# A change to a kernel

A Trainium2 kernel in raw Bass. Each change is traced through the code before it is run; then its result is given, and at the end why.

## The inputs

From the reference program:

~~~python
kernel_name = 'mk_gnn_resnorm_d1_gnn_r8_579c97'
_drawn_inputs = setup_inputs
def setup_inputs(seed: int=0):
    np.random.seed(seed)
    _w = jnp.asarray
    def _rec_inputs():
        import jax
        import jax.numpy as jnp
        _gk = jax.random.key(seed)
        x = -0.0001006 + 1 * jax.random.normal(jax.random.fold_in(_gk, 1), (6250, 96), jnp.float32)
        _s = jax.random.randint(jax.random.fold_in(_gk, 2), (50000,), 0, 6250, jnp.int32)
        _d = jax.random.randint(jax.random.fold_in(_gk, 3), (50000,), 0, 6250, jnp.int32)
        _loop = jnp.arange(6250, dtype=jnp.int32)
        src = jnp.concatenate([_s, _d, _loop])
        dst = jnp.concatenate([_d, _s, _loop])
        _o = jnp.argsort(dst, stable=True)
        src = src[_o]
        dst = dst[_o]
        return (x, src, dst)
    x, src, dst = _rec_inputs()
    def _L0_gnn_setup():
        import jax, jax.numpy as jnp
        import numpy as np
        N_NODES = 6250
        N_EDGES = 100000
        D_MODEL = 96
        HEADS = 4
        key = jax.random.key(seed)
        ks = jax.random.split(key, 6)
        scale = 1.0 / np.sqrt(D_MODEL)
        return {'embeds': jax.random.normal(ks[0], (N_NODES, D_MODEL), dtype=jnp.float32), 'qW': jax.random.normal(ks[1], (D_MODEL, D_MODEL), dtype=jnp.float32) * scale, 'kW': jax.random.normal(ks[2], (D_MODEL, D_MODEL), dtype=jnp.float32) * scale, 'vW': jax.random.normal(ks[3], (D_MODEL, D_MODEL), dtype=jnp.float32) * scale, 'rows': jax.random.randint(ks[4], (N_EDGES,), 0, N_NODES, dtype=jnp.int32), 'cols': jax.random.randint(ks[5], (N_EDGES,), 0, N_NODES, dtype=jnp.int32)}
    _L0_gnn_all = _L0_gnn_setup()
    _L0_gnn_in = {k: v for k, v in _L0_gnn_all.items() if k in ('qW', 'kW', 'vW')}
    del _L0_gnn_all
    return {'x': x, 'src': src, 'dst': dst, 'L0_gnn_qW': _L0_gnn_in['qW'], 'L0_gnn_kW': _L0_gnn_in['kW'], 'L0_gnn_vW': _L0_gnn_in['vW']}
def setup_inputs(seed=0):
    import zlib
    import numpy as np
    out = dict(_drawn_inputs(seed))
    spreads = {}
    factors = {}
    for name, (base, spread) in spreads.items():
        noise = np.random.default_rng([zlib.crc32(name.encode()), seed]).standard_normal(out[name].shape)
        drawn = base * np.exp(spread * noise) if base else spread * noise
        out[name] = jnp.asarray(drawn.astype(out[name].dtype))
    for name, factor in factors.items():
        out[name] = (out[name] * factor).astype(out[name].dtype)
    return out
~~~

## The kernel

This version passes the check below. Parts that the changes do not touch are left out, as marked.

~~~python
import concourse.bass as bass
from concourse import mybir
from contextlib import ExitStack
def gnn(nc, x, src, dst, qW, kW, vW, out):
    f32, i32, u16 = mybir.dt.float32, mybir.dt.int32, mybir.dt.uint16
    f16, bf16 = mybir.dt.float16, mybir.dt.bfloat16
    ALU = mybir.AluOpType
    ACT = mybir.ActivationFunctionType
    AX = mybir.AxisListType
    P = 128
    N, D = x.shape
    E = src.shape[0]
    HEADS = 4
    DH = D // HEADS
    NB = (N + P - 1) // P
# ... lines 16 to 18 left out
    RW = D + HEADS
    U = 5
    R = 8
# ... lines 22 to 30 stand in the diff
    TS, GT, left = [], [], 0
    for g, c in enumerate(GC):
        held = EP * c + left
# ... lines 34 to 40 left out
    GW = [t + XC for t in GT[:-1]] + GT[-1:]
    NCH = -(-max(TS) // P)
    IW = P * NCH + 1
    assert XC <= min(GT) and max(GW) <= 3 * P and NCH <= 4
    H = SU
    GK = [c // H for c in GC]
    ROUNDS = [[(k, min(k + 10, K)) for k in range(0, K, 10)] for K in GK]
# ... lines 48 to 50 left out
    V0 = [c // SU for c in C0]
    B0 = [sum(GT[:g]) // U for g in range(G + 1)]
    T0 = [b * U for b in B0]
    NT, NBT = T0[G], B0[G]
    CMAX, TMAX = max(GC), max(TS)
    assert TMAX + 1 <= 512 and P * TMAX < 1 << 16 and IW >= max(GW)
    PC = 7
# ... lines 58 to 115 stand in the diff
        def sb(name, shape, dt):
            return ctx.enter_context(nc.sbuf_tensor(name, shape, dt))
        def pb(name, shape, dt):
            return ctx.enter_context(nc.psum_tensor(name, shape, dt))
        def sem(name):
            return ctx.enter_context(nc.semaphore(name))
        iota_i = sb("iota_i", [P, IW], i32)
        iota_f = sb("iota_f", [P, IW], f32)
        iota_s = sb("iota_s", [P, P, SU], f16)
# ... lines 125 to 127 left out
        part_f = sb("part_f", [P, 1], f32)
        ident_f = sb("ident_f", [P, P], f32)
        iota_t = sb("iota_t", [P, P, U], bf16)
        ident_bf = sb("ident_bf", [P, P], bf16)
        tri_h = sb("tri_h", [P, P], f16)
        ones_h = sb("ones_h", [P, P], f16)
        last_p = sb("last_p", [P, 1], f32)
        weigh_h = sb("weigh_h", [P, P], f16)
        rows_f = sb("rows_f", [P, 4], f32)
        times_f = sb("times_f", [P, 4], f32)
        plus_f = sb("plus_f", [P, 4], f32)
# ... lines 139 to 142 left out
        acc = sb("acc", [P, NB, RW], f32)
# ... lines 144 to 173 left out
        after = sb("after", [NB, IW], f16)
# ... lines 175 to 204 left out
        oneh = sb("oneh", [P, 2, U, P], f32)
        T1 = TS[0] + 1
        iota_d = oneh[:, :, :, :].rearrange("p i u n -> p (i u n)").bitcast(f16)[:, 0:T1 * KD]
        iota_d = iota_d.rearrange("p (t c) -> p t c", c=KD)
# ... lines 209 to 213 left out
        wv = sb("wv", [P, 2, U, RW], f32)
        den = sb("den", [P, NB, HEADS], f32)
        stats = sb("stats", [P, NB, 6], f32)
        both = sb("both", [P, NB], f32)
# ... lines 218 to 220 left out
        inv = sb("inv", [P, NB], f32)
        shift = sb("shift", [P, NB], f32)
# ... lines 223 to 228 left out
              for i in range(2)]
        def end_bufs(memory, first):
            return [memory[:, i * CH:(i + 1) * CH].rearrange("p (b d) -> p b d", d=D)
# ... lines 232 to 238 stand in the diff
        ps_q = [pb(f"ps_q{i}", [P, 512], f32) for i in range(2)]
        ps_r = [pb(f"ps_r{i}", [P, 512], f32) for i in range(2)]
        ps_p = ps_r + ps_t
        s_x = [sem(f"s_x{i}") for i in range(4)]
        s_xe = [sem(f"s_xe{i}") for i in range(NPC)]
        s_two = sem("s_two")
        s_xl = sem("s_xl")
        s_w = sem("s_w")
        s_src = [sem("s_src0"), sem("s_src1")]
# ... lines 248 to 253 stand in the diff
        s_prj = sem("s_prj")
        s_prjc = sem("s_prjc")
        s_kvst = [sem(f"s_kvst{i}") for i in range(3)]
# ... lines 257 to 292 left out
        s_res = sem("s_res")
        s_acc = sem("s_acc")
        s_den = sem("s_den")
        s_div = sem("s_div")
        s_var = sem("s_var")
        s_std = sem("s_std")
        s_inv = sem("s_inv")
# ... lines 300 to 305 stand in the diff
            if not (isinstance(v, int) and v <= 0):
                eng.wait_ge(s, v)
        def follow(eng, tiles, unit, pieces):
            for what in PLAN:
                if what[0] == "piece":
                    if what[1] in pieces:
                        pieces[what[1]](what[2])
                elif what[0] == "sort":
# ... lines 314 to 333 stand in the diff
            a = min(v1, v0 + 2)
            b = a + max(0, v1 - 1 - a) // 2 * 2
            for v in range(v0, a):
# ... lines 337 to 343 left out
        def there(n):
            return not isinstance(n, int) or 0 <= n < NBT
        def blocks_of(engine, n):
            return nc.values_load_multi_w_load_instructions(
                blk_s[0:1, bass.ds(n * U, U)], engines=[engine], min_val=0, max_val=NB - 1,
                skip_runtime_bounds_check_because="clamped when the table is made")[1]
        block = ctx.enter_context(nc.Block())
        @block.sync
        def _(sp):
# ... lines 353 to 362 left out
            sp.dma_start(src_i[:, GC[0]:EC], src_rows[:, GC[0]:EC]).then_inc(s_src[1], 16)
            sp.dma_start(dst_i[:, :], dst.rearrange("(p c) -> p c", c=EC)).then_inc(s_dst, 16)
            for i in (2, 3):
                load_x(i, xc[:, i], s_x[i])
            sp.wait_ge(s_xpad, 1)
            sp.dma_start(xlast[0:LASTB, :], x[(NB - 1) * P:N, :]).then_inc(s_xl, 16)
            kv_rows = kv_dram.rearrange("(i b p) d -> i p b d", p=P, b=PC)
            for i in range(NPC):
                if i + 4 < NPC:
                    sp.wait_ge(s_xt, 2 * i + 2)
                    load_x(i + 4, xc[:, i % 4], s_x[i % 4])
                sp.wait_ge(s_prjc, PC * (i + 1))
                sp.dma_start(kv_rows[i], stg[:, i % 3, :, D:3 * D]).then_inc(s_kvst[i % 3], 16)
            sp.wait_ge(s_bin, V0[G])
# ... lines 377 to 388 stand in the diff
            sp.wait_ge(s_out, 16 * (NPC + 1))
        @block.gpsimd
        def _(pool):
            nc.gpsimd.iota(iota_i[:, :], [[1, IW]], base=0, channel_multiplier=0).then_inc(s_iota, 1)
# ... lines 393 to 398 stand in the diff
                nc.gpsimd.tensor_copy(qt[:, i * PC:(i + 1) * PC, :], stg[:, i % 3, :, 0:D]).then_inc(s_qi, 1)
            for i in range(NPC):
                copy_q(i)
            pool.wait_ge(s_prj, NB)
            nc.gpsimd.memset(acc[:, :, :], 0.0).then_inc(s_acc0, 1)
            for i in range(3):
                pool.wait_ge(s_kvst[i], 16 * ((NPC - i + 2) // 3))
            pool.wait_ge(s_qi, NPC)
            for g in range(G):
                pool.wait_ge(s_sorted, g + 1)
                for n in range(B0[g], B0[g + 1]):
                    nm = n % R
                    wait(pool, s_wv, n - R + 1)
                    wait(pool, s_res, n - Y + 1)
                    pool.sem_inc(s_past, 1)
                    for u in range(U):
                        nc.gpsimd.indirect_dma_start(
                            kv[:, nm, u, :], None, kv_dram,
                            bass.IndirectOffsetOnAxis(ap=dst_s[:, n * U + u:n * U + u + 1], axis=0)
                        ).then_inc(s_kv[nm], 16)
# ... lines 419 to 424 stand in the diff
        @block.tensor
        def _(pe):
            def transpose_x(i):
                pe.wait_ge(s_x[i % 4], 16 * (i // 4 + 1))
                if i == 0:
                    pe.wait_ge(s_const, 1)
                if i == NPC - 1:
                    pe.wait_ge(s_xl, 16)
                for h, (a, b) in enumerate(((0, 4), (4, PC))):
                    wait(pe, s_xtc, 2 * i + h - 1)
                    for j in range(a, b):
                        xb = xlast[:, :] if i * PC + j == NB - 1 else xc[:, i % 4, j, :]
# ... lines 437 to 444 stand in the diff
                    b = i * PC + j
                    if j == 0 or j == 4:
# ... lines 447 to 449 left out
                    wait(pe, s_prjc, b - 3)
                    nc.tensor.matmul(ps_p[b % 4][:, 0:3 * D], xT[i % 2][:, j, :], w_all[:, :],
                                     start=True, stop=True).then_inc(s_prj, 1)
            def tally(g, r):
                C, K = GC[g], GK[g]
                marks = steps_m[0:EP, 0:NB * C].rearrange("p (b c) -> p b c", b=NB)
                a, b = ROUNDS[g][r]
                ps = (ps_a, ps_b)[r % 2]
                if r == 0:
                    pe.wait_ge(s_mark, g + 1)
                    wait(pe, s_sorted, g)
                if r >= 2:
                    pe.wait_ge(s_tev, TV0[g] + r - 1)
                for j in range(H):
                    last = nc.tensor.matmul(ps[0:EP, 0:NB * (b - a)], ident_h[0:EP, 0:EP],
                                            marks[:, :, j * K + a:j * K + b], start=j == 0, stop=j == H - 1)
                last.then_inc(s_tally, 1)
            def count(g):
# ... lines 468 to 471 left out
            def table(g):
# ... lines 473 to 482 left out
            def turn(g):
# ... lines 484 to 486 left out
                for i, ps in enumerate((ps_a, ps_b)):
                    for k in range(NCH):
                        to = ps[:, k * P:(k + 1) * P]
# ... lines 490 to 495 left out
            def pick(g):
                pe.wait_ge(s_turned, g + 1)
                w, parts = GW[g], [(k, min(P, TS[g] - k * P)) for k in range(-(-TS[g] // P))]
# ... lines 499 to 509 left out
            def unit(g, v, vm):
                w = TS[g] + 1
                first = isinstance(v, int) and v == V0[g]
                last = isinstance(v, int) and v == V0[g + 1] - 1
                if first:
                    pe.wait_ge(s_blk, g + 1)
                pe.wait_ge(s_lhs, v + 1)
                pe.wait_ge(s_theta, v + 1)
                for j in range(SU):
                    for ps, lhs in ((ps_a, lhs_a), (ps_b, lhs_b)):
                        steps = theta_d[:, vm, :, j] if g == 0 and j < KD else theta[:, vm, j, 0:w]
                        mm = nc.tensor.matmul(ps[:, 0:w], lhs[:, vm, :, j], steps,
                                              start=first and j == 0, stop=last and j == SU - 1)
                mm.then_inc(s_bin, 1)
            def tiles(m, mm, sorts):
                n, nm = m + 1, (mm + 1) % R
                if there(n):
                    blks = blocks_of(mybir.EngineType.PE, n)
                    if isinstance(n, int) and n == 0:
                        pe.wait_ge(s_qi, NPC)
                    pe.wait_ge(s_oneT, n + 1)
                    wait(pe, s_prod, n - 1)
                    for u in range(U):
                        last = nc.tensor.matmul(ps_q[nm % 2][:, u * D:(u + 1) * D],
                                                onehT[:, nm % 2, u * P:(u + 1) * P],
                                                qt[:, bass.ds(blks[u], 1), :].rearrange("p a d -> p (a d)"),
                                                start=True, stop=True)
                    last.then_inc(s_q, 1)
                n, nm = m - 1, (mm - 1) % R
                if there(n):
                    pe.wait_ge(s_wv, n + 1)
                    pe.wait_ge(s_onf, n + 1)
                    wait(pe, s_acc, U * (n - 1))
# ... lines 543 to 549 stand in the diff
                    wait(pe, s_oneT, n - 1)
                    for u in range(U):
# ... lines 552 to 563 stand in the diff
                    wait(act, s_prj, (i - 2) * PC + b)
# ... lines 565 to 572 stand in the diff
                    act.wait_ge(s_qi, i - 2)
                    act.wait_ge(s_kvst[i % 3], 16 * (i // 3))
                for j in range(PC):
                    b = i * PC + j
                    act.wait_ge(s_prj, b + 1)
                    nc.scalar.activation(stg[:, i % 3, j, :], ps_p[b % 4][:, 0:3 * D],
                                         ACT.Copy).then_inc(s_prjc, 1)
            def unit(g, v, vm, halves=(0, 1)):
                if isinstance(v, int) and v == V0[g]:
                    act.wait_ge(s_pos, g + 1)
                if 0 in halves:
                    wait(act, s_bin, v - 1)
                    act.sem_inc(s_past, 1)
                w = TS[g] + 1
                for j in range(KD if g == 0 else 0, SU):
                    if j * 2 // SU in halves:
                        last = nc.scalar.activation(theta[:, vm, j, 0:w], iota_f[0:EP, 0:w], ACT.Sign, scale=-1.0,
                                                    bias=pos_t[:, bass.ds(v * SU + j, 1)])
                if 1 in halves:
                    last.then_inc(s_theta, 1)
            def tally(g, r):
                K = GK[g]
                a, b = ROUNDS[g][r]
                if r == 0:
                    wait(act, s_pos, g)
                act.wait_ge(s_tally, TV0[g] + r + 1)
                kst = kst_m[:, 0:NB * (K + 2)].rearrange("p (b k) -> p b k", b=NB)
                nc.scalar.activation(kst[:, :, 2 + a:2 + b],
                                     (ps_a, ps_b)[r % 2][0:EP, 0:NB * (b - a)].rearrange("p (b k) -> p b k", b=NB),
                                     ACT.Copy).then_inc(s_tev, 1)
            def differ(g):
                w = TS[g] + 1
                act.wait_ge(s_bin, V0[g + 1])
                wait(act, s_sorted, g)
                nc.scalar.activation(cum_a[:, 0:w], ps_a[:, 0:w], ACT.Copy).then_inc(s_cum, 1)
                nc.scalar.activation(cum_b[:, 0:w], ps_b[:, 0:w], ACT.Copy).then_inc(s_cum, 1)
            def turn(g):
                act.wait_ge(s_turn, g + 1)
                wait(act, s_pick, g)
                for i, ps in enumerate((ps_a, ps_b)):
                    last = nc.scalar.activation(turned[:, i, :, :],
                                                ps[:, 0:P * NCH].rearrange("p (k n) -> p k n", n=P), ACT.Copy)
# ... lines 615 to 621 stand in the diff
                    nc.scalar.activation(wv[:, nm % 2, :, D:RW],
                                         clipped[:, nm % 2, :].rearrange("p (u h) -> p u h", h=HEADS),
                                         ACT.Exp).then_inc(s_exp, 1)
                n, nm = m + 2, (mm + 2) % R
                if there(n):
                    wait(act, s_q, n - 1)
                    act.wait_ge(s_ot, n + 1)
                    nc.scalar.activation(onehT[:, nm % 2, :], ps_t[nm % 2][:, 0:U * P // 2].bitcast(bf16),
                                         ACT.Copy).then_inc(s_oneT, 1)
                n, nm = m + 1, (mm + 1) % R
                if there(n):
                    wait(act, s_res, n - 1)
                    act.wait_ge(s_one, n + 1)
# ... lines 635 to 650 stand in the diff
                    last.then_inc(s_y, 1)
        @block.vector
        def _(dve):
            own = [0]
            def link(ins):
                own[0] += 1
# ... lines 657 to 673 stand in the diff
                return (C, steps_m[0:EP, 0:NB * C].rearrange("p (b c) -> p b c", b=NB),
                        place_m[:, 0:14 * C].rearrange("p (b c) -> p b c", c=C),
# ... lines 676 to 704 left out
            def pair(g, i):
                C, K = GC[g], GK[g]
                if i == 0:
                    link(nc.vector.tensor_scalar(rank_u[:, 0:K], bin_u[:, 0:K], 0.0, None, ALU.mult))
                for d in range(1 + 3 * i, 4 + 3 * i):
                    to = rank_u if d == 1 else same_u
                    link(nc.vector.tensor_tensor(to[:, d * K:C], bin_u[:, d * K:C], bin_u[:, 0:C - d * K],
                                                 ALU.is_equal))
# ... lines 713 to 733 stand in the diff
                dve.wait_ge(s_pre, g + 1)
                tend, start = ends[:, 0, :], ends[:, 1, :]
# ... lines 736 to 756 left out
            def bounds(g):
# ... lines 758 to 768 left out
                link(nc.vector.tensor_tensor(diag[:, :, :], ends[:, :, :],
                                             ident_f[:, 0:NB].unsqueeze(1).to_broadcast([P, 4, NB]), ALU.mult))
                link(nc.vector.tensor_reduce(end_p[:, :], diag[:, :, :], axis=AX.X, op=ALU.add))
                upto = end_p[0:NB, 2:3]
# ... lines 773 to 778 stand in the diff
                nc.vector.tensor_scalar(wafter[:, 0:GW[g]], iota_f[0:NB, 0:GW[g]], upto, None,
                                        ALU.is_ge).then_inc(s_after, 1)
            def table(g):
                dve.wait_ge(s_tab, g + 1)
                to = ps_a[:, 480:480 + 2 * NCH].rearrange("p (k i) -> p k i", i=2)
# ... lines 784 to 798 left out
            def choose(g):
# ... lines 800 to 808 left out
            def base(g, i):
                K = GK[g]
# ... lines 811 to 816 left out
            def select(g, i):
                C, steps, pl, _, kb = group_views(g)
                K, n = GK[g], NB // 7
                bs = slice(n * i, n * (i + 1))
                to = pl[:, 0:n, :] if i == 0 else pl[:, n:2 * n, :]
# ... lines 822 to 826 left out
            def tree(g):
                C, _, pl, _, _ = group_views(g)
                for n, h in ((7, 3), (4, 2), (2, 1)):
                    link(nc.vector.tensor_tensor(pl[:, 0:h, :], pl[:, 0:h, :], pl[:, n - h:n, :], ALU.add))
            def own_position(g):
                C, _, pl, _, _ = group_views(g)
# ... lines 833 to 838 left out
                if g == 0:
                    link(nc.vector.tensor_scalar(pos_h[:, :], t, 0.5, None, ALU.add))
# ... lines 841 to 846 stand in the diff
                    return a[:, cols].unsqueeze(1).to_broadcast([EP, P, SU])
                if g == 0:
                    nc.vector.tensor_tensor(theta_d[:, vm, :, :], iota_d[0:EP, :, :],
                                            pos_h[:, cols].unsqueeze(1).to_broadcast([EP, T1, SU])[:, :, 0:KD],
                                            ALU.is_le)
                wait(dve, s_lhs, v - 1)
                nc.vector.tensor_tensor(lhs_1[:, vm, :, :], iota_s[0:EP, :, :], spread(pos_p),
                                        ALU.is_equal).then_inc(s_one_lhs, 1)
                between(0)
                dve.wait_ge(s_one_lhs, v + 1)
                nc.vector.tensor_tensor(lhs_a[:, vm, :, :], lhs_1[:, vm, :, :], spread(pay_a), ALU.mult)
                between(1)
                nc.vector.tensor_tensor(lhs_b[:, vm, :, :], lhs_1[:, vm, :, :], spread(pay_b),
                                        ALU.mult).then_inc(s_lhs, 1)
            def differ(g):
                T = TS[g]
# ... lines 863 to 869 left out
            def pick(g):
                T, t0 = GT[g], T0[g]
                to = loc_s[:, t0:t0 + T]
# ... lines 873 to 877 left out
                at = iota_i[:, 0:T]
# ... lines 879 to 883 left out
                nc.vector.tensor_tensor(dst_s[:, t0:t0 + T], a, pad, ALU.add).then_inc(s_sorted, 1)
# ... lines 885 to 893 left out
            coming = {}
            def tiles(m, mm, sorts):
                def add_up(u):
# ... lines 897 to 902 stand in the diff
                def build():
                    n, nm = m + 2, (mm + 2) % R
                    if there(n):
                        wait(dve, s_ot, n - 3)
                        wait(dve, s_onf, n - 3)
                        nc.vector.tensor_tensor(ohb[:, nm % 4, :, :], iota_t[:, :, :],
                                                loc_s[:, bass.ds(n * U, U)].unsqueeze(1).to_broadcast([P, P, U]),
                                                ALU.is_equal).then_inc(s_one, 1)
                def multiply():
                    n, nm = m, mm
                    if there(n):
                        dve.wait_ge(s_kv[nm], (n - nm) * (16 * U // R) + 16 * U)
                        dve.wait_ge(s_q, n + 1)
                        nc.vector.tensor_tensor(prod[:, nm % 2, :].rearrange("p (u d) -> p u d", u=U),
                                                ps_q[nm % 2][:, 0:U * D].rearrange("p (u d) -> p u d", u=U),
                                                kv[:, nm, :, 0:D], ALU.mult).then_inc(s_prod, 1)
                def weigh():
                    n, nm = m - 1, (mm - 1) % R
                    if there(n):
                        dve.wait_ge(s_exp, n + 1)
                        nc.vector.tensor_tensor(
                            wv[:, nm % 2, :, 0:D].rearrange("p u (h d) -> p u h d", h=HEADS),
                            kv[:, nm, :, D:2 * D].rearrange("p u (h d) -> p u h d", h=HEADS),
                            wv[:, nm % 2, :, D:RW].unsqueeze(3).to_broadcast([P, U, HEADS, DH]),
                            ALU.mult).then_inc(s_wv, 1)
                def reduce():
                    n, nm = m, mm
                    if there(n):
                        dve.wait_ge(s_prod, n + 1)
                        nc.vector.tensor_reduce(score[:, nm % 2, :],
                                                prod[:, nm % 2, :].rearrange("p (h d) -> p h d", d=DH),
                                                axis=AX.X, op=ALU.add).then_inc(s_score, 1)
                def clip():
                    n, nm = m, mm
                    if there(n):
                        dve.wait_ge(s_score, n + 1)
                        nc.vector.tensor_scalar(clipped[:, nm % 2, :], score[:, nm % 2, :], -10.0, 10.0,
# ... lines 940 to 956 stand in the diff
                    return
                if isinstance(m, int) and m == NBT - 2:
# ... lines 959 to 961 left out
                if there(m - 2):
                    blks = blocks_of(mybir.EngineType.DVE, m - 2)
                    dve.wait_ge(s_res, m - 2 + 1)
                add_up(0)
                reduce()
                add_up(1)
                build()
# ... lines 969 to 975 stand in the diff
            follow(dve, tiles, unit, {"count": count, "table": table, "own": own_position, "pay": pay,
                                      "bounds": bounds, "choose": choose, "differ": differ, "pick": pick,
# ... lines 978 to 981 left out
            dve.wait_ge(s_acc, NT)
# ... lines 983 to 985 left out
            def total(i):
# ... lines 987 to 995 left out
                last.then_inc(s_two, 1)
                dve.wait_ge(s_two, i + 1)
                for n in range(i * PC, (i + 1) * PC):
# ... lines 999 to 1006 stand in the diff
                nc.vector.tensor_scalar(var[:, a:b], var[:, a:b], 1.0 / D, 1e-5, ALU.mult, ALU.add)
                link(nc.vector.scalar_tensor_tensor(apart[:, a:b], apart[:, a:b], 0.25, apart[:, a:b],
# ... lines 1009 to 1032 stand in the diff
    import numpy as _np
    import concourse.bacc as _bacc
    from concourse import mybir as _mybir
# ... lines 1036 to 1038 left out
    for name in _INS:
        a = _np.ascontiguousarray(inputs[name])
        arrays[f"in_{name}_dram"] = a
        args.append(nc.dram_tensor(f"in_{name}_dram", a.shape, _mybir.dt.from_np(a.dtype), kind="ExternalInput").ap())
    for i, (shape, dtype) in enumerate(_OUTS):
        dt = _mybir.dt.from_np(_np.dtype(dtype))
        args.append(nc.dram_tensor(f"out_{i}_dram", shape, dt, kind="ExternalOutput").ap())
# ... lines 1046 to 1049 left out
~~~

## The check

Each version is built for the chip and then run in the instruction-level simulator with its race detector on. The run must end, and the outputs must be finite and agree with the reference within bounds. A version can fail by a data race, a semaphore race, a deadlock, NaN or inf, wrong values, a read of memory that it has not written, or a refusal by the build. The simulator fills memory that was never written with NaN and refuses most reads of bytes that still belong to an earlier tile.

## Change 1, to the kernel above

~~~diff
--- before.py
+++ after.py
@@ -22,9 +22,9 @@
     SU = 10
     KD = 4
     L = 2
-    LS = 4
+    LS = (3, 4, 4, 4)
     Y = 6
-    GC = [180, 150, 170, 190, 160]
+    GC = [140, 110, 140, 190, 270]
     G = len(GC)
     assert sum(GC) == EC and all(c % SU == 0 for c in GC)
     PAD = NB * (P - 1)
@@ -58,58 +58,55 @@
     NPC = NB // PC
     assert NPC * PC == NB
     PLAN = []
-    def plan_iters(m, count):
-        end = m + count
-        looped = min(max(m, R), end)
-        reps = max(0, min(end, NBT - L) - looped) // R
-        PLAN.append(("iters", m, 0, [None] * (looped - m)))
-        PLAN.append(("loop", looped, reps, 0, 0, (0,) * R))
-        PLAN.append(("iters", looped + reps * R, 0, [None] * (end - looped - reps * R)))
-        return end
-    def plan_woven(m, g):
-        v, end = V0[g], V0[g + 1]
-        n = max(2, R - m)
-        PLAN.append(("iters", m, g, list(range(v, min(v + n, end + 1)))))
-        m, v = m + min(n, end + 1 - v), v + min(n, end + 1 - v)
-        reps = max(0, end - v) // R
-        PLAN.append(("loop", m, reps, g, v, (1,) * R))
-        m, v = m + reps * R, v + reps * R
-        PLAN.append(("iters", m, g, list(range(v, end + 1))))
-        return m + end + 1 - v
+    def plan_iters(m, count, units=()):
+        units = list(units) + [()] * (count - len(units))
+        PLAN.append(("iters", m, 0, units))
+        return m + count
+    def plan_last(m):
+        looped = max(m, R)
+        PLAN.append(("iters", m, 0, [()] * (looped - m)))
+        reps = max(0, NBT - L - looped) // R
+        PLAN.append(("loop", looped, reps))
+        PLAN.append(("iters", looped + reps * R, 0, [()] * (NBT + 2 - looped - reps * R)))
+    def shares(count, parts):
+        return [count * k // parts for k in range(parts + 1)]
     def plan():
         def rank(g):
             return ([f"mark{i}" for i in range(4)] + [f"tally{r}" for r in range(len(ROUNDS[g]))]
                     + ["pay", "pair0", "pair1", "pair2", "count", "base0", "base1", "bounds"]
                     + [f"sel{i}" for i in range(7)] + ["table", "tree", "own"])
-        project_after = {f"tally{len(ROUNDS[0]) - 1}": (0,), "count": (1,), "base0": (2, 3), "sel0": (4,), "table": (5, 6)}
+        project_after = {"mark3": ("lift",), f"tally{len(ROUNDS[0]) - 1}": (0,), "count": (1,), "base1": (2,),
+                         "table": (3, 4, 5, 6)}
         for name in rank(0):
             PLAN.append(("piece", name, 0))
             for i in project_after.get(name, ()):
-                PLAN.append(("piece", "project", i))
+                PLAN.append(("piece", "lift", 0) if i == "lift" else ("piece", "project", i))
         PLAN.append(("sort", 0, V0[0], V0[0] + 2))
         PLAN.append(("piece", "choose", 0))
         PLAN.append(("sort", 0, V0[0] + 2, V0[1]))
         for name in ("differ", "turn", "pick"):
             PLAN.append(("piece", name, 0))
         m = -L
-        for g in range(G - 1):
-            end = B0[g + 1] - LS
-            spare = end - 3 - (V0[g + 2] - V0[g + 1] + 1) - m
-            assert spare > 2
-            names = rank(g + 1) + ["choose"]
-            at = 0
-            for k in range(spare):
+        for g in range(1, G):
+            end = B0[g] - LS[g - 1]
+            count = end - m - 2
+            names = rank(g) + ["choose"]
+            units = V0[g + 1] - V0[g] + 1
+            ranked = round(count * (12 * GC[g] + 1000) / (34 * GC[g] + 1000))
+            at = shares(len(names), ranked)
+            for k in range(ranked):
                 m = plan_iters(m, 1)
-                to = len(names) * (k + 1) // spare
-                for name in names[at:to]:
-                    PLAN.append(("piece", name, g + 1))
-                at = to
-            m = plan_woven(m, g + 1)
-            for name in ("differ", "turn", "pick"):
-                m = plan_iters(m, 1)
-                PLAN.append(("piece", name, g + 1))
+                for name in names[at[k]:at[k + 1]]:
+                    PLAN.append(("piece", name, g))
+            at = shares(units, count - ranked)
+            PLAN.append(("iters", m, g, [tuple(range(V0[g] + a, V0[g] + b)) for a, b in zip(at, at[1:])]))
+            m = plan_iters(m + count - ranked, 1)
+            PLAN.append(("piece", "differ", g))
+            PLAN.append(("piece", "turn", g))
+            m = plan_iters(m, 1)
+            PLAN.append(("piece", "pick", g))
             assert m == end
-        plan_iters(m, NBT + 2 - m)
+        plan_last(m)
     plan()
     kv_dram = nc.dram_tensor("kv_table", [NB * P, 2 * D], f32).ap()
     with ExitStack() as ctx:
@@ -232,7 +229,8 @@
                     for i in range(first, first + NPC)]
         xe = end_bufs(steps_m[:, 0:2 * NPC * CH].bitcast(f32), 0)
         yout = end_bufs(kv_m, 0)
-        PAIRS = [(0, 2), (2, 4), (4, 6), (6, NPC)]
+        PARTS = [(0, 1), (1, 3), (3, 5), (5, NPC)]
+        HALF = 4
         ps_a = pb("ps_a", [P, 512], f32)
         ps_b = pb("ps_b", [P, 512], f32)
         ps_t = [pb(f"ps_t{i}", [P, 512], f32) for i in range(2)]
@@ -248,6 +246,9 @@
         s_dst = sem("s_dst")
         s_iota = sem("s_iota")
         s_const = sem("s_const")
+        s_ramp = sem("s_ramp")
+        s_wide = sem("s_wide")
+        s_times = sem("s_times")
         s_xpad = sem("s_xpad")
         s_xt = sem("s_xt")
         s_xtc = sem("s_xtc")
@@ -300,6 +301,7 @@
         s_y = sem("s_y")
         s_ylast = sem("s_ylast")
         s_bn = sem("s_bn")
+        s_last = sem("s_last")
         s_out = sem("s_out")
         s_past = sem("s_past")
         def wait(eng, s, v):
@@ -314,20 +316,15 @@
                     sort_stretch(eng, unit, *what[1:4])
                 elif what[0] == "iters":
                     _, m0, g, units = what
-                    for k, v in enumerate(units):
-                        if v is not None and unit:
-                            v -= eng is nc.tensor
-                        sorts = v is not None and unit and V0[g] <= v < V0[g + 1]
-                        tiles(m0 + k, (m0 + k) % R, (g, v, v % 2) if sorts else None)
+                    for k, vs in enumerate(units):
+                        late = eng is nc.tensor
+                        sorts = [(g, v - late, (v - late) % 2) for v in vs if V0[g] <= v - late < V0[g + 1]]
+                        tiles(m0 + k, (m0 + k) % R, sorts if unit else ())
                 elif what[2]:
-                    _, m0, reps, g, v0, pattern = what
-                    v0 -= eng is nc.tensor
+                    _, m0, reps = what
                     with eng.Fori(0, reps, 1) as i:
                         for k in range(R):
-                            v = v0 + sum(pattern[:k])
-                            sorts = pattern[k] and unit
-                            tiles(i * R + (m0 + k), (m0 + k) % R,
-                                  (g, i * sum(pattern) + v, v % 2) if sorts else None)
+                            tiles(i * R + (m0 + k), (m0 + k) % R, ())
         def sort_stretch(eng, unit, g, v0, v1):
             if not unit:
                 return
@@ -377,12 +374,12 @@
             for i in range(NPC):
                 load_x(i, xe[i], s_xe[i])
             for i in range(NPC):
-                sp.wait_ge(s_y, i + 1)
+                sp.wait_ge(s_y, min(i, NPC - 2) + 1)
+                wait(sp, s_ylast, i - (NPC - 3))
                 if i < NPC - 1:
                     sp.dma_start(out[i * PC * P:(i + 1) * PC * P, :].rearrange("(b p) d -> p b d", p=P),
                                  yout[i]).then_inc(s_out, 16)
                 else:
-                    sp.wait_ge(s_ylast, 1)
                     sp.dma_start(out[i * PC * P:(NB - 1) * P, :].rearrange("(b p) d -> p b d", p=P),
                                  yout[i][:, 0:PC - 1, :]).then_inc(s_out, 16)
                     sp.dma_start(out[(NB - 1) * P:N, :], yout[i][0:LASTB, PC - 1, :]).then_inc(s_out, 16)
@@ -393,6 +390,10 @@
             nc.gpsimd.iota(part_i[:, :], [[1, 1]], base=0, channel_multiplier=1).then_inc(s_iota, 1)
             nc.gpsimd.memset(ones_h[:, :], 1.0).then_inc(s_iota, 1)
             nc.gpsimd.memset(xlast[:, :], 0.0).then_inc(s_xpad, 1)
+            for k, (a, b) in enumerate(((P * 8 - 1, 0), (-P * 8, 1), (-P * 8, 0), (P * 8, 0))):
+                nc.gpsimd.memset(times_f[:, k:k + 1], float(a))
+                last = nc.gpsimd.memset(plus_f[:, k:k + 1], float(b))
+            last.then_inc(s_times, 1)
             nc.gpsimd.memset(dif[:, :, :], 0.0).then_inc(s_zero, 1)
             def copy_q(i):
                 pool.wait_ge(s_prjc, PC * (i + 1))
@@ -419,6 +420,7 @@
             pool.wait_ge(s_bin, V0[G])
             for i in range(NPC):
                 pool.wait_ge(s_den, 1 if i == 0 else 2)
+                wait(pool, s_two, i)
                 y = acc[:, i * PC:(i + 1) * PC, 0:D].rearrange("p b (h d) -> p b h d", h=HEADS)
                 nc.gpsimd.tensor_tensor(y, y, den[:, i * PC:(i + 1) * PC, :].unsqueeze(3)
                                         .to_broadcast([P, PC, HEADS, DH]), ALU.mult).then_inc(s_div, 1)
@@ -437,8 +439,6 @@
                         last = nc.tensor.transpose(ps_q[h][0:D, (j - a) * P:(j - a + 1) * P], xb, ident_f[:, :])
                     last.then_inc(s_xt, 1)
             def project(i):
-                if i == 0:
-                    transpose_x(0)
                 if i + 1 < NPC:
                     transpose_x(i + 1)
                 for j in range(PC):
@@ -543,7 +543,10 @@
                     for u in range(U):
                         last = nc.tensor.matmul(ps_r[nm % 2][:, u * RW:(u + 1) * RW], oneh[:, nm % 2, u, :],
                                                 wv[:, nm % 2, u, :], start=True, stop=True)
-                    last.then_inc(s_res, 1)
+                        if isinstance(n, int) and n == NBT - 1:
+                            last.then_inc(s_last, 1)
+                    if not (isinstance(n, int) and n == NBT - 1):
+                        last.then_inc(s_res, 1)
                 n, nm = m + 2, (mm + 2) % R
                 if there(n):
                     pe.wait_ge(s_one, n + 1)
@@ -552,12 +555,17 @@
                         last = nc.tensor.transpose(ps_t[nm % 2][:, u * P // 2:(u + 1) * P // 2].bitcast(bf16),
                                                    ohb[:, nm % 4, :, u], ident_bf[:, :])
                     last.then_inc(s_ot, 1)
-                if sorts:
-                    unit(*sorts)
-            follow(pe, tiles, unit, {"project": project, "count": count, "table": table, "turn": turn, "pick": pick,
-                                     **{f"tally{r}": lambda g, r=r: tally(g, r) for r in range(len(ROUNDS[G - 1]))}})
+                for sort in sorts:
+                    unit(*sort)
+            follow(pe, tiles, unit, {"lift": transpose_x, "project": project, "count": count, "table": table, "turn": turn, "pick": pick,
+                                     **{f"tally{r}": lambda g, r=r: tally(g, r) for r in range(max(len(r) for r in ROUNDS))}})
         @block.scalar
         def _(act):
+            act.wait_ge(s_ramp, 1)
+            nc.scalar.activation(iota_s[:, :, :], iota_f[:, 0:P].unsqueeze(2).to_broadcast([P, P, SU]), ACT.Copy)
+            nc.scalar.activation(iota_d, iota_f[:, 0:T1].unsqueeze(2).to_broadcast([P, T1, KD]), ACT.Copy)
+            nc.scalar.activation(iota_t[:, :, :], iota_f[:, 1:P + 1].unsqueeze(2).to_broadcast([P, P, U]),
+                                 ACT.Copy).then_inc(s_wide, 1)
             def copy_xt(i):
                 for h, (a, b) in enumerate(((0, 4), (4, PC))):
                     act.wait_ge(s_xt, 2 * i + h + 1)
@@ -565,8 +573,6 @@
                     nc.scalar.activation(xT[i % 2][:, a:b, :].rearrange("p b n -> p (b n)"),
                                          ps_q[h][0:D, 0:(b - a) * P], ACT.Copy).then_inc(s_xtc, 1)
             def project(i):
-                if i == 0:
-                    copy_xt(0)
                 if i + 1 < NPC:
                     copy_xt(i + 1)
                 if i >= 3:
@@ -615,7 +621,7 @@
                 last.then_inc(s_turned, 1)
             def tiles(m, mm, sorts):
                 if sorts:
-                    unit(*sorts, halves=(0,))
+                    unit(*sorts[0], halves=(0,))
                 n, nm = m, mm
                 if there(n):
                     act.wait_ge(s_clip, n + 1)
@@ -635,16 +641,18 @@
                     nc.scalar.activation(oneh[:, nm % 2, :, :], ohb[:, nm % 4, :, :].rearrange("p n u -> p u n"),
                                          ACT.Copy).then_inc(s_onf, 1)
                 if sorts:
-                    unit(*sorts, halves=(1,))
-            follow(act, tiles, unit, {"project": project, "differ": differ, "turn": turn,
-                                      **{f"tally{r}": lambda g, r=r: tally(g, r) for r in range(len(ROUNDS[G - 1]))}})
+                    unit(*sorts[0], halves=(1,))
+                for sort in sorts[1:]:
+                    unit(*sort)
+            follow(act, tiles, unit, {"lift": copy_xt, "project": project, "differ": differ, "turn": turn,
+                                      **{f"tally{r}": lambda g, r=r: tally(g, r) for r in range(max(len(r) for r in ROUNDS))}})
             act.wait_ge(s_wv, NBT)
-            for j, (a, b) in enumerate(PAIRS):
+            for j, (a, b) in enumerate(PARTS):
                 act.wait_ge(s_var, j + 1)
                 nc.scalar.activation(std[:, a * PC:b * PC], var[:, a * PC:b * PC], ACT.Sqrt).then_inc(s_std, 1)
                 act.wait_ge(s_inv, j + 1)
-                for i in range(a, b):
-                    for k in range(PC if i < NPC - 1 else 4):
+                for i in range(a, min(b, NPC - 1)):
+                    for k in range(PC if i < NPC - 2 else HALF):
                         n = i * PC + k
                         last = nc.scalar.activation(yout[i][:, k, :], acc[:, n, 0:D], ACT.Identity,
                                                     scale=inv[:, n:n + 1], bias=shift[:, n:n + 1])
@@ -657,17 +665,19 @@
                 ins.then_inc(s_own, 1)
                 dve.wait_ge(s_own, own[0])
             dve.wait_ge(s_iota, 3)
-            nc.vector.tensor_copy(iota_f[:, :], iota_i[:, :])
+            nc.vector.tensor_copy(iota_f[:, :], iota_i[:, :]).then_inc(s_ramp, 1)
             nc.vector.tensor_copy(iota_u[:, :], iota_i[:, 0:NB])
             link(nc.vector.tensor_copy(part_f[:, :], part_i[:, :]))
-            nc.vector.tensor_copy(iota_t[:, :, :], iota_f[:, 1:P + 1].unsqueeze(2).to_broadcast([P, P, U]))
             nc.vector.tensor_scalar(ident_bf[:, :], iota_f[:, 0:P], part_f[:, 0:1], None, ALU.is_equal)
             nc.vector.tensor_scalar(ident_h[:, :], iota_f[:, 0:P], part_f[:, 0:1], None, ALU.is_equal)
             nc.vector.tensor_scalar(tri_h[:, :], iota_f[:, 0:P], part_f[:, 0:1], None, ALU.is_gt)
             nc.vector.tensor_scalar(ident_f[:, :], iota_f[:, 0:P], part_f[:, 0:1], None,
                                     ALU.is_equal).then_inc(s_const, 1)
-            link(nc.vector.tensor_copy(iota_s[:, :, :],
-                                       iota_f[:, 0:P].unsqueeze(2).to_broadcast([P, P, SU])))
+            link(nc.vector.tensor_scalar(last_p[:, :], part_f[:, :], float(NB - 1), float(-NB), ALU.is_equal, ALU.mult))
+            for k in range(NCH):
+                nc.vector.tensor_scalar(rows_f[:, k:k + 1], part_f[:, :], float(k * P), None, ALU.add)
+            link(nc.vector.tensor_scalar(last_p[:, :], last_p[:, :], 1.0, None, ALU.add))
+            nc.vector.tensor_scalar(weigh_h[:, :], ones_h[:, :], last_p[:, 0:1], None, ALU.mult)
             dve.wait_ge(s_const, 1)
             def group_views(g):
                 C, K = GC[g], GK[g]
@@ -713,21 +723,9 @@
                     if d > 1:
                         link(nc.vector.tensor_tensor(rank_u[:, d * K:C], rank_u[:, d * K:C], same_u[:, d * K:C],
                                                      ALU.add))
-            def constants():
-                link(nc.vector.tensor_scalar(last_p[:, :], part_f[:, :], float(NB - 1), float(-NB), ALU.is_equal, ALU.mult))
-                for k in range(NCH):
-                    nc.vector.tensor_scalar(rows_f[:, k:k + 1], part_f[:, :], float(k * P), None, ALU.add)
-                for k, (a, b) in enumerate(((P * 8 - 1, 0), (-P * 8, 1), (-P * 8, 0), (P * 8, 0))):
-                    nc.vector.tensor_scalar(times_f[:, k:k + 1], part_f[:, :], 0.0, float(a), ALU.mult, ALU.add)
-                    nc.vector.tensor_scalar(plus_f[:, k:k + 1], part_f[:, :], 0.0, float(b), ALU.mult, ALU.add)
-                link(nc.vector.tensor_scalar(last_p[:, :], last_p[:, :], 1.0, None, ALU.add))
-                nc.vector.tensor_scalar(weigh_h[:, :], ones_h[:, :], last_p[:, 0:1], None, ALU.mult)
-                link(nc.vector.tensor_copy(iota_d, iota_f[:, 0:T1].unsqueeze(2).to_broadcast([P, T1, KD])))
             def count(g):
                 K = GK[g]
                 _, _, _, kst, _ = group_views(g)
-                if g == 0:
-                    constants()
                 dve.wait_ge(s_tev, TV0[g + 1])
                 link(nc.vector.tensor_reduce(cnt_f[:, :], kst[:, :, 2:K + 2], axis=AX.X, op=ALU.add))
                 nc.vector.tensor_copy(cnt[:, :], cnt_f[:, :]).then_inc(s_cnt, 1)
@@ -773,6 +771,8 @@
                 if g:
                     link(nc.vector.tensor_tensor(wend_p[:, :], end_p[:, 2:3], extra[:, :], ALU.add))
                     upto = wend_p[0:NB, 0:1]
+                if g == 0:
+                    dve.wait_ge(s_times, 1)
                 nc.vector.scalar_tensor_tensor(coef[:, :], times_f[0:NB, :], end_p[0:NB, 3:4], plus_f[0:NB, :],
                                                ALU.mult, ALU.add)
                 nc.vector.tensor_scalar(after[:, :], iota_f[0:NB, :], end_p[0:NB, 0:1], None, ALU.is_ge)
@@ -841,6 +841,8 @@
                 nc.vector.tensor_scalar(pos_t[:, c0:c1], t, 0.5, None, ALU.add).then_inc(s_pos, 1)
                 dve.wait_ge(s_pos, g + 1)
             def unit(g, v, vm, between=lambda i: None):
+                if isinstance(v, int) and v == 0:
+                    dve.wait_ge(s_wide, 1)
                 wait(dve, s_bin, v - 1)
                 cols = bass.ds(v * SU, SU)
                 def spread(a):
@@ -897,6 +899,8 @@
                     n, nm = m - 2, (mm - 2) % R
                     if there(n):
                         wait(dve, s_acc, n * U + u)
+                        if isinstance(n, int) and n == NBT - 1:
+                            dve.wait_ge(s_last, u + 1)
                         at = acc[:, bass.ds(blks[u], 1), :].rearrange("p a d -> p (a d)")
                         nc.vector.tensor_tensor(at, at, ps_r[nm % 2][:, u * RW:(u + 1) * RW],
                                                 ALU.add).then_inc(s_acc, 1)
@@ -940,17 +944,15 @@
                                                 ALU.max, ALU.min).then_inc(s_clip, 1)
                 blks = None
                 if isinstance(m, int) and m >= NBT - 1:
-                    if there(m - 1):
+                    if m == NBT - 1:
                         coming[m - 1] = blocks_of(mybir.EngineType.DVE, m - 1)
-                    if there(m - 2):
-                        blks = coming[m - 2]
+                        coming[m] = blocks_of(mybir.EngineType.DVE, m)
+                    blks = coming[m - 2]
+                    weigh()
+                    if m - 2 < NBT - 1:
                         dve.wait_ge(s_res, m - 2 + 1)
-                    if m < NBT:
-                        weigh()
                     for u in range(U):
                         add_up(u)
-                    if m >= NBT:
-                        weigh()
                     multiply()
                     reduce()
                     clip()
@@ -969,7 +971,9 @@
                 clip()
                 add_up(2)
                 if sorts:
-                    unit(*sorts, between=lambda i: add_up(3 + i))
+                    unit(*sorts[0], between=lambda i: add_up(3 + i))
+                    for sort in sorts[1:]:
+                        unit(*sort)
                 else:
                     add_up(3)
                     add_up(4)
@@ -999,8 +1003,8 @@
                     last = nc.vector.bn_stats(stats[:, n, :], acc[:, n, 0:D])
                 last.then_inc(s_bn, 1)
             def spread_of(j):
-                a, b = PAIRS[j][0] * PC, PAIRS[j][1] * PC
-                dve.wait_ge(s_bn, PAIRS[j][1])
+                a, b = PARTS[j][0] * PC, PARTS[j][1] * PC
+                dve.wait_ge(s_bn, PARTS[j][1])
                 nc.vector.tensor_tensor(var[:, a:b], stats[:, a:b, 2], stats[:, a:b, 5], ALU.add)
                 nc.vector.tensor_tensor(both[:, a:b], stats[:, a:b, 1], stats[:, a:b, 4], ALU.add)
                 link(nc.vector.tensor_tensor(apart[:, a:b], stats[:, a:b, 1], stats[:, a:b, 4], ALU.subtract))
@@ -1009,24 +1013,30 @@
                                                     ALU.mult, ALU.mult))
                 nc.vector.tensor_tensor(var[:, a:b], var[:, a:b], apart[:, a:b], ALU.add).then_inc(s_var, 1)
             def scale_of(j):
-                a, b = PAIRS[j][0] * PC, PAIRS[j][1] * PC
+                a, b = PARTS[j][0] * PC, PARTS[j][1] * PC
                 dve.wait_ge(s_std, j + 1)
                 link(nc.vector.reciprocal(inv[:, a:b], std[:, a:b]))
                 nc.vector.scalar_tensor_tensor(shift[:, a:b], both[:, a:b], -0.5, inv[:, a:b],
                                                ALU.mult, ALU.mult).then_inc(s_inv, 1)
-            for j, (a, b) in enumerate(PAIRS):
+            for j, (a, b) in enumerate(PARTS):
                 for i in range(a, b):
                     total(i)
                     if j and i == a:
                         scale_of(j - 1)
                 spread_of(j)
-            scale_of(len(PAIRS) - 1)
-            dve.wait_ge(s_inv, len(PAIRS))
-            for k in range(4, PC):
-                n = (NPC - 1) * PC + k
-                last = nc.vector.tensor_scalar(yout[NPC - 1][:, k, :], acc[:, n, 0:D], inv[:, n:n + 1],
+            scale_of(len(PARTS) - 1)
+            dve.wait_ge(s_inv, len(PARTS))
+            for k in range(HALF, PC):
+                n = (NPC - 2) * PC + k
+                last = nc.vector.tensor_scalar(yout[NPC - 2][:, k, :], acc[:, n, 0:D], inv[:, n:n + 1],
                                                shift[:, n:n + 1], ALU.mult, ALU.add)
             last.then_inc(s_ylast, 1)
+            n = (NPC - 1) * PC
+            y = yout[NPC - 1]
+            link(nc.vector.tensor_tensor(y, acc[:, n:NB, 0:D], inv[:, n:NB].unsqueeze(2).to_broadcast([P, PC, D]),
+                                         ALU.mult))
+            nc.vector.tensor_tensor(y, y, shift[:, n:NB].unsqueeze(2).to_broadcast([P, PC, D]),
+                                    ALU.add).then_inc(s_ylast, 1)
 _INS = ['x', 'src', 'dst', 'L0_gnn_qW', 'L0_gnn_kW', 'L0_gnn_vW']
 _OUTS = [((6250, 96), 'float32')]
 def kernel(**inputs):
~~~

### Trace

1. The diff in order:
- `LS` becomes a tuple, `GC` becomes 140/110/140/190/270; this changes C, K and TS.
- The planner is rewritten: `plan_last`, `shares`, unit tuples, a `lift` piece.
- `PAIRS` becomes `PARTS`, `HALF = 4`; new semaphores `s_ramp`, `s_wide`, `s_times`, `s_last`.
- `follow` passes lists of sorts, with `late` for TensorE.
- SP output waits change; Pool memsets `times_f`/`plus_f` and waits on `s_two`.
- PE and ACT move the first x transpose into `lift`.
- PE's last tile increments `s_last` per matmul instead of `s_res`, on bank `ps_r[nm % 2]`.
- ACT writes `iota_s`, `iota_d`, `iota_t`.
- DVE startup takes over `constants()`; `unit` waits on `s_wide`; `add_up` waits on `s_last`; the tail is reordered and finishes blocks 5 and 6.

2. Group sizes. 140+110+140+190+270 = 850, all divisible by 10; with E = 106250, EP = 125. Units per group are 14, 11, 14, 19, 27. For C=270, K=27, rounds are (0,10),(10,20),(20,27), and NB*10 = 490 columns fit a bank of 512. The piece dictionary now uses the longest `ROUNDS`, so `tally2` exists. A group has roughly 270*125/128 = 264 tiles plus padding, which leaves TMAX below 512. The lines forming TS, GT and XC, and most buffer sizes, are left out, so no space total can be formed.

3. Plan lengths. A group takes `ranked`, then `count - ranked`, then 1 and 1, which is `count + 2 = end - m`, so `assert m == end` holds. With LS of 3, `pick(1)` follows iteration m = B0[1]-4. Could `build()` reach tile B0[1] before that? It builds m+2, reaching B0[1] at m = B0[1]-2, after `pick`. Closed.

4. Several units in an iteration. Take v and v+1 on DVE, with PE running v-1 and v. DVE's second unit needs `wait(dve, s_bin, v-1)` with its own v+1, so s_bin >= v: PE's unit v-1, whose lhs and theta came an iteration earlier. PE first needs `s_one` for m+2, from `build()`, which stands before the units on DVE. ACT's second unit has the same need, after its `s_clip` and `s_ot` waits, both fed earlier in the iteration. A third unit needs PE's unit v, fed by the first. The buffers alternate by v%2, freed by the same s_bin wait. No cycle.

5. `lift`. Does `copy_xt(0)` come before anything that needs it? PE `transpose_x(0)` waits for s_x and s_const; ACT copies; then PE `project(0)` starts with `transpose_x(1)` and waits for s_xtc >= 1. Tally uses ps_a/ps_b, projection ps_r/ps_t, lift ps_q. The banks are distinct and the two engines follow the same plan order.

6. Constants. `iota_f` is written with `s_ramp`, which ACT awaits. ACT's three copies run on a strict FIFO queue, as the Trainium skill states on its PSUM page, and the last increments `s_wide`; DVE waits at v == 0, the first integer unit, before `iota_d`, `iota_s` and later `iota_t` are read. `iota_d` aliases `oneh`, but ACT's first `oneh` write needs `s_one` from `build()` after the group 0 sort. `ones_h` is covered by s_iota >= 3. `last_p` is linked before `weigh_h` reads it. `times_f` is covered by `s_times` before the first `coef`. These close.

7. The tail after division. PARTS are (0,1),(1,3),(3,5),(5,7). ACT yields s_y for i = 0..5, six increments. SP for i=5 waits s_y >= 6 and s_ylast >= 1; for i=6, s_y >= 6 and s_ylast >= 2. DVE writes rows 4..6 of block 5, increments, then writes block 6 through a link and increments again. Counts match; `s_out` still has NPC+1 DMAs. Pool's `wait(pool, s_two, i)` asks only for earlier totals.

8. `coming`. At m = NBT-1 it stores NBT-2 and NBT-1; iterations NBT and NBT+1 use them. The entry NBT-3 must come from the left-out line under `m == NBT - 2`. Weigh now precedes the adds: is wv free? ACT's exp for n follows `wait(act, s_res, n - 1)` of an iteration earlier, so the matmuls of n-2 are complete. Closed.

9. `s_res` loses its last increment. Its largest remaining demands are NBT-1 from DVE (`m - 2 < NBT - 1`), NBT-2 from ACT and NBT-6 from Pool. All are met by NBT-1 increments, so no waiter hangs.

10. The last tile's results. PE at n = NBT-1 issues five matmuls into `ps_r[nm % 2][:, u * RW:(u + 1) * RW]`, each with `last.then_inc(s_last, 1)`. `ps_r` is [P, 512] fp32, 2048 bytes a partition, one whole bank; the slices are columns 0..99, 100..199, up to 499 of that one bank. DVE in `add_up(u)` does `dve.wait_ge(s_last, u + 1)` and reads slice u. At u=0 the wait is met with s_last = 1 while matmuls 1 to 4 are still to write the same bank in all four quadrants. Is there another wait that holds DVE until matmul 4?

11. At m = NBT+1 the `s_res` wait is skipped, `weigh`, `multiply` and the rest have no tile, and `wait(dve, s_acc, n * U + u)` concerns DVE's own adds. PE's `wait(pe, s_acc, U * (n - 1))` is passed before the first of the five and does not hold the later ones back. So the read of slice 0 and the write of slice 1 are unordered; the same holds for each u below 4. Column ranges are disjoint, so no bytes are shared. The Trainium skill's PSUM page says, however, that a TensorE write and a VectorE read in one bank and quadrant collide even at disjoint columns, and that the guard must be per bank. DVE's five adds for tile NBT-2 may delay it past PE, but that is timing only.

12. The earlier form incremented `s_res` only on the fifth matmul, so it ordered the entire bank; that protection is gone for this tile. No other new access was found unordered. Left-out sizes leave a small chance of a build refusal, and a check that looks only at bytes or at actual overlap could let the tile pass. The likeliest first failure is an unordered PE write against a DVE read in the same PSUM bank at the last tile.

Verdict before the run: it fails with a data race (chance of passing: 36 in 100).

### Result

The version failed with a data race.

~~~text
PsumBankConflict: PSUM bank conflict (core 0): DVE READ(ps_r1) and the earlier PE WRITE(ps_r1) both use PSUM bank 7, partitions 0-31, and nothing orders them: the earlier instruction is PE instruction #4701 and engine DVE is only synchronized with PE instructions through #4697.
Prior Instruction I-12701 :  PE Matmult out=[dt.float32@ps_r1_set+400:[[512, 128], [1, 100]]] in=[dt.float32@wv_set+900:[[1000, 128], [1, 100]], dt.float32@oneh_set+1152:[[1280, 128], [1, 128]]] start_tensor_calc=True stop_tensor_calc=True tile_size=(128, 128) tile_position=(0, 0)  update:S[s_last]++1
Current Instruction I-23925 : DVE TensorTensor out=[dt.float32@acc_set:R[DVE_tmp_23930][[4900, 128], [1, 100]]] in=[dt.float32@acc_set:R[DVE_tmp_23930][[4900, 128], [1, 100]], dt.float32@ps_r1_set:[[512, 128], [1, 100]]] op=AluOpType.add  update:S[s_acc]++1
~~~

## Trying a fix

Steps 10 and 11 found this: PE #4701 is matmul u = 4 (`ps_r1` columns 400 to 499), the DVE add reads u = 0, and `s_last` = 1 reaches only #4697. Each early read needs its own bank; `ps_t` and `ps_q` are idle then.

~~~diff
--- before.py
+++ after.py
@@ -238,4 +238,9 @@
         ps_r = [pb(f"ps_r{i}", [P, 512], f32) for i in range(2)]
         ps_p = ps_r + ps_t
+        def result(n, nm, u):
+            bank = ps_r[nm % 2]
+            if isinstance(n, int) and n == NBT - 1:
+                bank = ([bank] + ps_t + ps_q)[u]
+            return bank[:, u * RW:(u + 1) * RW]
         s_x = [sem(f"s_x{i}") for i in range(4)]
         s_xe = [sem(f"s_xe{i}") for i in range(NPC)]
@@ -542,5 +547,5 @@
                     wait(pe, s_acc, U * (n - 1))
                     for u in range(U):
-                        last = nc.tensor.matmul(ps_r[nm % 2][:, u * RW:(u + 1) * RW], oneh[:, nm % 2, u, :],
+                        last = nc.tensor.matmul(result(n, nm, u), oneh[:, nm % 2, u, :],
                                                 wv[:, nm % 2, u, :], start=True, stop=True)
                         if isinstance(n, int) and n == NBT - 1:
@@ -903,5 +908,5 @@
                             dve.wait_ge(s_last, u + 1)
                         at = acc[:, bass.ds(blks[u], 1), :].rearrange("p a d -> p (a d)")
-                        nc.vector.tensor_tensor(at, at, ps_r[nm % 2][:, u * RW:(u + 1) * RW],
+                        nc.vector.tensor_tensor(at, at, result(n, nm, u),
                                                 ALU.add).then_inc(s_acc, 1)
                 def build():
~~~

The last tile's five products take five banks, so `s_last` >= u + 1 orders the whole bank read. PE already waited for `s_oneT` >= NBT, which frees `ps_t`; `s_wv` >= NBT follows `s_prod` >= NBT through score, clip and exp, which frees `ps_q`. No space or count changes. The remaining risk is a fault in the rewritten tail that the conflict hid. Chance of passing: 85 in 100.

The patched version passed the check.

The run confirms that five banks for the last tile remove the conflict, and that no fault behind it stops the simulated check; the patched version was not run on a chip. The patch cures the fault: `s_last` >= u + 1 still lets DVE add slice u while later matmuls run, so that overlap stays. It gives up no part of the change and adds no wait, but borrows `ps_t` and `ps_q` for the last tile.

## Why change 1 failed

The rule that decides the case is on the Trainium skill's PSUM page: guard PSUM by bank × quadrant, not by address. Before change 1, the last tile's single `s_res` increment came with the fifth matmul, so DVE read only after PE had finished with the bank.

A chip would be exposed too: that page reports `PSUM_COLLISION` and wrong data for readers when the accesses overlap. This kernel was not run there.

The trace in hindsight. The forecast made before the first run was right, by the real cause. Steps 10 and 11 decided it, and both hold. Step 2's tile total and step 8's entry for NBT-3 lean on left-out lines. The patched version keeps the rest of change 1, so its pass settles for the simulator the doubts about space, the woven units, `s_res` losing an increment, and the reordered tail.

To carry over. When a change splits one completion increment into per-slice increments on PSUM, check whether the slices share a bank and quadrant: a wait for one slice does not order its reader against TensorE's later writes there.
